# Filtered graph convolution, then signed tanh graph attention, with residual layer norms

A Trainium2 kernel in raw Bass, and a series of changes to it. Each change is traced through the code, then its result is given.

The kernel makes four passes of adjacency products over eight row blocks of 512, sixteen tiles a block, and a last pass whose tiles are multiplied by the tanh of scores. SP loads tiles into the seven slots of `ring`, while two tiles a block stay in `kept`; ACT rounds each tile into `high`, DVE (Pool for steps 5 and 11 of pass 3) writes the remainder into `low`, and PE accumulates three products per half tile into `acc`, or into `score` for blocks 6 and 7 of pass 1. The epilogue of each finished block, but for the last block of the last pass, is spread over the steps of the next block by the dictionaries `AHEAD` and `CLOSE`, and passes through `out_t`, `small`, `rows` and `small2`. In pass 3 and the last pass Pool computes the inverse deviation, and in pass 3 also the residual sum. Counted semaphores order the engines, most of them awaited at a value computed from pass, block and step.

## The inputs

The reference program's inputs, by name, type and shape:

~~~text
x: float32 [4096, 128]
adj: float32 [4096, 4096]
L0_gnn_W1: float32 [128, 128]
L0_gnn_f1: float32 [4096]
L0_gnn_W2: float32 [128, 128]
L0_gnn_f2: float32 [4096]
L1_gnn_W1: float32 [128, 128]
L1_gnn_W2: float32 [128, 128]
L1_gnn_Wf: float32 [128, 128]
~~~

## The kernel

This version passes the check below.

~~~python
import numpy as np
import concourse.bass as bass
import concourse.mybir as mybir
F32 = mybir.dt.float32
F32R = mybir.dt.float32r
ALU = mybir.AluOpType
ACT = mybir.ActivationFunctionType
P = 128
N = 4096
D = 128
IB = 512
NI = N // IB
RC = IB // P
TC = 2
TW = TC * IB
NT = N // (TC * P)
KEPT = 2
NS = NT - KEPT
LEAD = 3
RING = 7
SPLITS = 4
TANHS = 4
POOL_PASS = 3
POOL_STEPS = (5, 11)
LAST = 4
SHORT = 6
NSHORT = NT // 2
EPS = 1e-5
def build(nc, adj, x_rows, x_cols, weights, filters, identity, out):
    base = nc.sbuf_base
    place = [(base + 31) // 32 * 32]
    def sb(name, free, dtype, at=None):
        if at is None:
            at = place[0]
            place[0] += -(-free * 4 // 32) * 32
        return nc.alloc_sbuf_tensor_at(name, [P, free], dtype, offset=at), at
    v = [[None, None], [None, None]]
    v[0][0], _ = sb("v_even_high", N, F32R)
    v[0][1], _ = sb("v_even_low", N, F32R)
    v[1][0], odd_at = sb("v_odd_high", N, F32R)
    v[1][1], odd_low_at = sb("v_odd_low", N, F32R)
    x_t, _ = sb("x_t", N, F32, odd_at)
    tanh_tiles, _ = sb("tanh_tiles", TANHS * TW, F32, odd_at)
    late_tiles, _ = sb("late_tiles", KEPT * TW, F32, odd_low_at)
    kept, kept_at = sb("kept", NI * KEPT * TW, F32)
    kept_r, _ = sb("kept_r", NI * KEPT * TW, F32R, kept_at)
    KB = KEPT * TW
    H4_HIGH, H4_LOW, H3, RESIDUAL = 0, IB, 2 * IB, 3 * IB
    ring, _ = sb("ring", RING * TW, F32)
    high, _ = sb("high", SPLITS * TW, F32R)
    low, _ = sb("low", SPLITS * TW, F32R)
    h3_high, _ = sb("h3_high", 2 * IB, F32R)
    h3_low, _ = sb("h3_low", 2 * IB, F32R)
    out_t, _ = sb("out_t", IB, F32)
    rows, _ = sb("rows", IB, F32)
    x1_t, _ = sb("x1_t", IB, F32)
    w, _ = sb("w", 5 * D, F32)
    filt, _ = sb("filt", 2 * NI * RC, F32)
    ident, _ = sb("ident", P, F32)
    stats, _ = sb("stats", RC * 6, F32)
    moments, _ = sb("moments", RC * 2, F32)
    variance, _ = sb("variance", RC, F32)
    rstd, _ = sb("rstd", RC, F32)
    power, _ = sb("power", RC, F32)
    minus, _ = sb("minus", RC, F32)
    shift, _ = sb("shift", RC, F32)
    assert place[0] <= nc.sbuf_usable_end, (place[0], nc.sbuf_usable_end)
    acc = nc.alloc_psum_tensor("acc", [P, 2 * IB], F32)
    score = nc.alloc_psum_tensor("score", [P, 2 * TW], F32)
    small = nc.alloc_psum_tensor("small", [P, IB], F32)
    small2 = nc.alloc_psum_tensor("small2", [P, IB], F32)
    sem = {}
    for name in (
        "weights_loaded", "late_loaded", "x_loaded", "stored",
        "tile_used", "rows_ready", "x1t_ready", "h34_ready", "score_ready",
        "high_ready", "out_t_ready", "v_high_ready", "x1t_copied", "h3_copied", "h4_high_ready",
        "h3_high_ready", "tanh_ready", "norm_ready",
        "low_ready", "rows_taken", "v_low_ready", "stats_ready", "stats_seen", "moments_ready", "variance_ready",
        "h4_low_ready", "signed_ready", "last_norm_ready",
        "power_ready", "pool_low_ready", "rstd_ready", "partial_ready", "residual_ready", "h3_low_ready", "shift_ready", "minus_ready",
    ):
        sem[name] = nc.alloc_semaphore(name)
    ring_loaded = [nc.alloc_semaphore(f"ring_loaded{s}") for s in range(RING)]
    xt_loaded = [nc.alloc_semaphore(f"xt_loaded{g}") for g in range(NI)]
    def tile_at(n, short=False):
        if short:
            return KEPT + RING + n if n < NSHORT - 1 else KEPT - 1
        return KEPT + n if n < NS else n - NS
    EARLY_STEPS = tuple(n for n in range(NT) if tile_at(n) not in [tile_at(k, True) for k in range(NSHORT)])
    EARLY_GROUPS = max(tile_at(n) for n in EARLY_STEPS) * TC // RC + 1
    def tile_in(n, block, short=False):
        if n < (NSHORT - 1 if short else NS):
            return ring[:, (n % RING) * TW:(n % RING + 1) * TW]
        return kept[:, bass.ds(block * KB + tile_at(n, short) * TW, TW)]
    def tile_in_last(t):
        if t < NS:
            return ring[:, (t % RING) * TW:(t % RING + 1) * TW]
        return late_tiles[:, (t - NS) * TW:(t - NS + 1) * TW]
    def split_slot(buffer, t):
        return buffer[:, (t % SPLITS) * TW:(t % SPLITS + 1) * TW]
    def tanh_slot(t):
        return tanh_tiles[:, (t % TANHS) * TW:(t % TANHS + 1) * TW]
    def bank(block):
        return acc[:, bass.ds((block % 2) * IB, IB)]
    def early_bank(block):
        return score[:, bass.ds(block * IB - SHORT * IB, IB)]
    def group(buffer, g):
        return buffer[:, bass.ds(g * IB, IB)]
    def kept_part(buffer, block, part):
        return buffer[:, bass.ds(block * KB + part, IB)]
    def chunk(c):
        return slice(c * D, (c + 1) * D)
    def weight(k):
        return w[:, k * D:(k + 1) * D]
    W1, W2, W3, W4, WF = range(5)
    def tiles_before(q, I, short=False):
        if short:
            return I * NSHORT + (NI * NT + SHORT * (NT - NSHORT))
        return I * NT + (q * NI * NT - (NI - SHORT) * (NT - NSHORT) * (q > 1))
    def wait_tile_loaded(eng, q, I, n, short=False):
        if short:
            fills = I + (NI * 2 + SHORT + 1)
        else:
            fills = I * 2 + (q * NI * 2 - (NI - SHORT) * (q > 1) + n // RING + 1)
        eng.wait_ge(ring_loaded[n % RING], fills * 16)
    def pool_steps(q):
        return POOL_STEPS if q == POOL_PASS else ()
    def wait_low(eng, q, I, n, short=False):
        if n < 0 and not short:
            I, n = I - 1, n + NT
            if isinstance(I, int) and I < 0:
                q, I = q - 1, NI - 1
        helped = pool_steps(q)
        if n in helped:
            eng.wait_ge(sem["pool_low_ready"], I * len(helped) + (helped.index(n) + 1))
        else:
            if short:
                before = tiles_before(q, I, True)
            else:
                before = I * (NT - len(helped)) + (tiles_before(q, 0) - NI * len(POOL_STEPS) * (q > POOL_PASS))
            eng.wait_ge(sem["low_ready"], before + (n + 1 - sum(k <= n for k in helped)))
    AHEAD = dict(evacuate=3, transpose=1, take=5, split=6, split_low=7, add=4, stats=5, moments=6,
                 norm=8, transpose2=7, x1t=10, project=9, project_out=12, project2=11, h4_low=13,
                 hf=14, hf_low=15)
    CLOSE = dict(evacuate=1, transpose=2, add=4, stats=5, moments=6, norm=9, transpose2=9, x1t=10,
                 project=10, project_out=11, project2=11, h4_low=11, hf=12, hf_low=12)
    FIRST_GROUP = tile_at(0) * TC // RC
    H3_SPLIT = 10
    block = nc.Block()
    block.__enter__()
    @block.sync
    def _(sp):
        def load_tile(row, n, tile):
            nc.sync.dma_start(ring[:, (n % RING) * TW:(n % RING + 1) * TW],
                              adj[bass.ds((row * NT + tile) * P, P), :]).then_inc(ring_loaded[n % RING], 16)
        def wait_slot(q, I, n, short=False):
            if short:
                wait_low(sp, q, I, n - NSHORT, True)
            elif q == 2 and isinstance(I, int) and n < RING:
                wait_low(sp, 1, NI - 1, n, True)
            else:
                wait_low(sp, q, I, n - RING if n >= RING else n - RING - KEPT)
        def load_pair(buffer, offset, row, tile):
            dst = buffer[:, bass.ds(offset, KB)].rearrange("p (t n) -> p t n", t=KEPT)
            src = adj[bass.ds((row * NT + tile) * P, KEPT * P), :].rearrange("(t p) n -> p t n", p=P)
            nc.sync.dma_start(dst, src).then_inc(sem["late_loaded"], 16)
        def load_x(I):
            nc.sync.dma_start(kept_part(kept, I, RESIDUAL),
                              x_rows[bass.ds(I * P, P), :]).then_inc(sem["x_loaded"], 16)
        def store_rows(J):
            sp.wait_ge(sem["norm_ready"], NI + J + 1)
            nc.sync.dma_start(out[bass.ds(J * P, P), :], rows[:, :]).then_inc(sem["stored"], 16)
        sp.sem_inc(sem["stored"], 16)
        nc.sync.dma_start(w[:, :], weights[:, :]).then_inc(sem["weights_loaded"], 16)
        nc.sync.dma_start(filt[:, :], filters[:, :]).then_inc(sem["weights_loaded"], 16)
        nc.sync.dma_start(ident[:, :], identity[:, :]).then_inc(sem["weights_loaded"], 16)
        def load_x_t(g):
            nc.sync.dma_start(x_t[:, g * IB:(g + 1) * IB],
                              x_cols[:, g * IB:(g + 1) * IB]).then_inc(xt_loaded[g], 16)
        load_x_t(FIRST_GROUP)
        for n in range(NS):
            if n >= RING:
                wait_slot(0, 0, n)
            load_tile(0, n, tile_at(n))
            if n + 1 < NI:
                load_x_t((FIRST_GROUP + n + 1) % NI)
            if n == RING:
                load_pair(kept, 0, 0, 0)
        with sp.Fori(1, NI) as I:
            for n in range(NS):
                wait_slot(0, I, n)
                load_tile(I, n, tile_at(n))
                if n == RING:
                    sp.wait_ge(sem["late_loaded"], I * 16)
                    load_pair(kept, I * KB, I, 0)
        for q in range(1, LAST):
            for n in range(NS):
                wait_slot(q, 0, n)
                load_tile(0, n, tile_at(n))
            with sp.Fori(1, SHORT if q == 1 else NI) as I:
                for n in range(NS):
                    wait_slot(q, I, n)
                    load_tile(I, n, tile_at(n))
                    if q == 3 and n == RING:
                        wait_low(sp, 3, I, -1)
                        load_x(I - 1)
            if q == 1:
                with sp.Fori(SHORT, NI) as I:
                    for n in range(NSHORT - 1):
                        wait_slot(q, I, n, True)
                        load_tile(I, n, tile_at(n, True))
        for n in range(NS):
            if n >= RING:
                sp.wait_ge(sem["signed_ready"], n - RING + 1)
            else:
                wait_slot(LAST, 0, n)
            load_tile(0, n, n)
            if n == RING:
                wait_low(sp, LAST, 0, -1)
                load_x(NI - 1)
            if n == RING + 1:
                sp.wait_ge(sem["tile_used"], tiles_before(LAST, 0))
                load_pair(late_tiles, 0, 0, NS)
        with sp.Fori(1, NI) as I:
            for n in range(NS):
                sp.wait_ge(sem["signed_ready"],
                           I * NT + (n - RING + 1 if n >= RING else n - RING + 1 - KEPT))
                load_tile(I, n, n)
                if n == RING + 1:
                    sp.wait_ge(sem["signed_ready"], I * NT)
                    load_pair(late_tiles, 0, I, NS)
                if n == NS - 2:
                    store_rows(I - 1)
        sp.wait_ge(sem["last_norm_ready"], 1)
        nc.sync.dma_start(out[(NI - 1) * P:NI * P, :], rows[:, :]).then_inc(sem["stored"], 16)
        sp.wait_ge(sem["stored"], (NI + 1) * 16)
    @block.tensor
    def _(pe):
        def project_x(k):
            g = (FIRST_GROUP + k) % NI
            pe.wait_ge(xt_loaded[g], 16)
            if k:
                pe.wait_ge(sem["v_low_ready"], k)
            for c in range(RC):
                last = nc.tensor.matmul(small[:, chunk(c)], lhsT=x_t[:, g * IB + c * P:g * IB + (c + 1) * P],
                                        rhs=weight(W1), start=True, stop=True)
            last.then_inc(sem["rows_ready"], 1)
        def add_tile(operand, total, n, tile, begin, end):
            for c in range(TC):
                J = tile * TC + c
                v_high, v_low = (v[operand][half][:, J * D:(J + 1) * D] for half in (0, 1))
                a_high, a_low = (split_slot(buf, n)[:, c * IB:(c + 1) * IB] for buf in (high, low))
                nc.tensor.matmul(total, lhsT=v_high, rhs=a_high, start=begin and c == 0, stop=False)
                nc.tensor.matmul(total, lhsT=v_high, rhs=a_low, start=False, stop=False)
                last = nc.tensor.matmul(total, lhsT=v_low, rhs=a_high, start=False,
                                        stop=end and c == TC - 1)
            return last
        def product(q, I, n):
            wait_low(pe, q, I, n)
            tile = n if q == LAST else tile_at(n)
            last = add_tile(q % 2, bank(I), n, tile, n == 0, n == NT - 1)
            last.then_inc(sem["tile_used"], 1)
        def product_and_early(I, n):
            wait_low(pe, 0, I, n)
            last = add_tile(0, bank(I), n, tile_at(n), n == 0, n == NT - 1)
            if n in EARLY_STEPS:
                last = add_tile(1, early_bank(I), n, tile_at(n), n == 0, False)
            last.then_inc(sem["tile_used"], 1)
        def short_product(I, n):
            wait_low(pe, 1, I, n, True)
            last = add_tile(1, early_bank(I), n, tile_at(n, True), False, n == NSHORT - 1)
            last.then_inc(sem["tile_used"], 1)
        def transposed_rows(q, J):
            pe.wait_ge(sem["out_t_ready"], J + (q * NI + 1))
            if q < LAST:
                pe.wait_ge(sem["rows_taken"], J + NI * (q + 1))
            if q == 3:
                if not (isinstance(J, int) and J == 0):
                    pe.wait_ge(sem["v_low_ready"], J + NI * LAST)
            if q == LAST:
                pe.wait_ge(sem["rows_taken"], J + NI * (q + 1))
                pe.wait_ge(sem["v_low_ready"], NI * (LAST + 1))
            for c in range(RC):
                if q == 1:
                    last = nc.tensor.matmul(small[:, chunk(c)], lhsT=out_t[:, c * P:(c + 1) * P],
                                            rhs=weight(W2), start=True, stop=True)
                else:
                    last = nc.tensor.transpose(small[:, chunk(c)], out_t[:, c * P:(c + 1) * P], ident[:, :])
            last.then_inc(sem["rows_ready"], 1)
        def transposed_x1(J):
            pe.wait_ge(sem["norm_ready"], J + 1)
            for c in range(RC):
                last = nc.tensor.transpose(small2[:, c * P:(c + 1) * P], rows[:, chunk(c)], ident[:, :])
            last.then_inc(sem["x1t_ready"], 1)
        def scores_operands(J):
            pe.wait_ge(sem["x1t_copied"], J + 1)
            nc.tensor.matmul(small[:, :], lhsT=weight(W3), rhs=x1_t[:, :], start=True, stop=True)
            nc.tensor.matmul(small2[:, :], lhsT=weight(W4), rhs=x1_t[:, :],
                             start=True, stop=True).then_inc(sem["h34_ready"], 1)
        def value_rows(J):
            pe.wait_ge(sem["h3_copied"], J + 1)
            for c in range(RC):
                last = nc.tensor.matmul(small[:, chunk(c)], lhsT=x1_t[:, c * P:(c + 1) * P],
                                        rhs=weight(WF), start=True, stop=True)
            last.then_inc(sem["rows_ready"], 1)
        def epilogue(q, J, t, at):
            if t == at["transpose"]:
                transposed_rows(q, J)
            if q == 3 and t == at["transpose2"]:
                transposed_x1(J)
            if q == 3 and t == at["project"]:
                scores_operands(J)
            if q == 3 and t == at["project2"]:
                value_rows(J)
        def scores(I, t):
            if not (isinstance(I, int) and I == 0 and t < 2):
                pe.wait_ge(sem["tanh_ready"], I * NT + (t - 1))
            for c in range(TC):
                J = t * TC + c
                g, r = J // RC, J % RC
                at = g * KB + r * P
                h4_high = kept_r[:, at + H4_HIGH:at + H4_HIGH + P]
                h4_low = kept_r[:, at + H4_LOW:at + H4_LOW + P]
                z = score[:, (t % 2) * TW + c * IB:(t % 2) * TW + (c + 1) * IB]
                b_high, b_low = (buf[:, bass.ds((I % 2) * IB, IB)] for buf in (h3_high, h3_low))
                nc.tensor.matmul(z, lhsT=h4_high, rhs=b_high, start=True, stop=False)
                nc.tensor.matmul(z, lhsT=h4_high, rhs=b_low, start=False, stop=False)
                last = nc.tensor.matmul(z, lhsT=h4_low, rhs=b_high, start=False, stop=True)
            last.then_inc(sem["score_ready"], 1)
        pe.wait_ge(sem["weights_loaded"], 3 * 16)
        project_x(0)
        for n in range(NT):
            if n % TC == 0:
                if n // TC + 1 < NI:
                    project_x(n // TC + 1)
                pe.wait_ge(sem["v_low_ready"], n // TC + 1)
            product(0, 0, n)
        with pe.Fori(0, SHORT - 1) as J:
            for n in range(NT):
                product(0, J + 1, n)
                epilogue(0, J, n, AHEAD)
        pe.wait_ge(sem["v_low_ready"], NI + EARLY_GROUPS)
        with pe.Fori(SHORT - 1, NI - 1) as J:
            for n in range(NT):
                product_and_early(J + 1, n)
                epilogue(0, J, n, AHEAD)
        for q in range(1, LAST):
            for n in range(NT):
                if n < NS and n % TC == 0:
                    pe.wait_ge(sem["v_low_ready"], q * NI + FIRST_GROUP + n // TC + 1)
                product(q, 0, n)
                epilogue(q - 1, NI - 1, n, AHEAD)
            with pe.Fori(0, (SHORT if q == 1 else NI) - 1) as J:
                for n in range(NT):
                    product(q, J + 1, n)
                    epilogue(q, J, n, AHEAD)
            if q == 1:
                with pe.Fori(SHORT - 1, NI - 1) as J:
                    for n in range(NSHORT):
                        short_product(J + 1, n)
                        epilogue(q, J, n, AHEAD)
        pe.wait_ge(sem["h3_low_ready"], 1)
        for t in range(LEAD):
            scores(0, t)
        for t in range(NT - LEAD):
            if (t + LEAD) % TC == 0:
                pe.wait_ge(sem["h4_low_ready"], (t + LEAD) // TC + 1)
            scores(0, t + LEAD)
            if t % TC == 0:
                pe.wait_ge(sem["v_low_ready"], LAST * NI + t // TC + 1)
            product(LAST, 0, t)
            epilogue(3, NI - 1, t, CLOSE)
        with pe.Fori(0, NI - 1) as J:
            pe.wait_ge(sem["h3_low_ready"], J + 2)
            pe.wait_ge(sem["v_low_ready"], (LAST + 1) * NI)
            for t in range(LEAD):
                scores(J + 1, t)
                product(LAST, J, NT - LEAD + t)
            for t in range(NT - LEAD):
                scores(J + 1, t + LEAD)
                product(LAST, J + 1, t)
                epilogue(LAST, J, t, CLOSE)
        for t in range(NT - LEAD, NT):
            product(LAST, NI - 1, t)
        transposed_rows(LAST, NI - 1)
    @block.scalar
    def _(act):
        def split_high(q, I, n, short=False):
            if q == LAST:
                act.wait_ge(sem["signed_ready"], I * NT + (n + 1))
                src = tanh_slot(n)
            else:
                if n < (NSHORT - 1 if short else NS):
                    wait_tile_loaded(act, q, I, n, short)
                elif q == 0 and n == NS:
                    act.wait_ge(sem["late_loaded"], (I + 1) * 16)
                src = tile_in(n, I, short)
            if not (q == 0 and isinstance(I, int) and n < SPLITS):
                act.wait_ge(sem["tile_used"],
                            tiles_before(q, I, short) + (n + 1 - SPLITS))
            nc.scalar.copy(split_slot(high, n), src).then_inc(sem["high_ready"], 1)
        def tanh_of(I, t):
            act.wait_ge(sem["score_ready"], I * NT + (t + 1))
            if not (isinstance(I, int) and I == 0 and t < TANHS):
                wait_low(act, LAST, I, t - TANHS)
            nc.scalar.activation(tanh_slot(t), score[:, (t % 2) * TW:(t % 2 + 1) * TW], ACT.Tanh,
                                 scale=-0.5).then_inc(sem["tanh_ready"], 1)
        def evacuate(q, J, short=False):
            act.wait_ge(sem["tile_used"], tiles_before(q, J, short) + (NSHORT if short else NT))
            if not (q == 0 and isinstance(J, int) and J == 0):
                act.wait_ge(sem["rows_ready"],
                            {3: J * 2 + (NI + q * NI), LAST: J + (NI + q * NI + NI)}.get(q, J + (NI + q * NI)))
            func = ACT.Relu if q == 1 else ACT.Copy
            nc.scalar.activation(out_t[:, :], early_bank(J) if short else bank(J), func).then_inc(sem["out_t_ready"], 1)
        def operand_high(q, J):
            if q == 1:
                act.wait_ge(sem["rows_ready"], J + (NI + q * NI + 1))
                src = small[:, :]
            else:
                act.wait_ge(sem["rows_taken"], J + (NI + q * NI + 1))
                src = rows[:, :]
            nc.scalar.copy(group(v[(q + 1) % 2][0], J), src).then_inc(sem["v_high_ready"], 1)
        def norm(q, J):
            n = J + (NI if q == LAST else 0)
            act.wait_ge(sem["shift_ready"], n + 1)
            for c in range(RC):
                last = nc.scalar.activation(rows[:, chunk(c)], rows[:, chunk(c)], ACT.Identity,
                                            bias=shift[:, c:c + 1], scale=rstd[:, c:c + 1])
            last.then_inc(sem["norm_ready"], 1)
        def copy_x1t(J):
            act.wait_ge(sem["x1t_ready"], J + 1)
            nc.scalar.copy(x1_t[:, :], small2[:, :]).then_inc(sem["x1t_copied"], 1)
        def copy_h34(J):
            act.wait_ge(sem["h34_ready"], J + 1)
            nc.scalar.copy(kept_part(kept, J, H3), small[:, :]).then_inc(sem["h3_copied"], 1)
            nc.scalar.copy(kept_part(kept_r, J, H4_HIGH), small2[:, :]).then_inc(sem["h4_high_ready"], 1)
        def hf_high(J):
            act.wait_ge(sem["rows_ready"], (J + 1) * 2 + LAST * NI)
            nc.scalar.copy(group(v[0][0], J), small[:, :]).then_inc(sem["v_high_ready"], 1)
        def h3_split(I, parity):
            nc.scalar.copy(h3_high[:, bass.ds(parity * IB, IB)],
                           kept_part(kept, I, H3)).then_inc(sem["h3_high_ready"], 1)
        def epilogue(q, J, t, at, short=False):
            if t == at["evacuate"]:
                evacuate(q, J, short)
            if q < 3 and t == (at["take"] if q == 1 else at["split"]):
                operand_high(q, J)
            if q >= 3 and t == at["norm"]:
                norm(q, J)
            if q == 3 and t == at["x1t"]:
                copy_x1t(J)
            if q == 3 and t == at["project_out"]:
                copy_h34(J)
            if q == 3 and t == at["hf"]:
                hf_high(J)
        for n in range(NT):
            if n % TC == 0:
                k = n // TC
                act.wait_ge(sem["rows_ready"], k + 1)
                nc.scalar.copy(group(v[0][0], (FIRST_GROUP + k) % NI), small[:, :]).then_inc(
                    sem["v_high_ready"], 1)
            split_high(0, 0, n)
        for q in range(LAST):
            if q:
                for n in range(NT):
                    split_high(q, 0, n)
                    epilogue(q - 1, NI - 1, n, AHEAD, q == 2)
            with act.Fori(0, (SHORT if q == 1 else NI) - 1) as J:
                for n in range(NT):
                    split_high(q, J + 1, n)
                    epilogue(q, J, n, AHEAD)
            if q == 1:
                for J in range(SHORT - 1, NI - 1):
                    for n in range(NSHORT):
                        split_high(q, J + 1, n, True)
                        epilogue(q, J, n, AHEAD, J >= SHORT)
        act.wait_ge(sem["h3_copied"], 1)
        h3_split(0, 0)
        act.wait_ge(sem["tile_used"], tiles_before(LAST, 0))
        tanh_of(0, 0)
        for t in range(NT - 1):
            tanh_of(0, t + 1)
            split_high(LAST, 0, t)
            epilogue(3, NI - 1, t, CLOSE)
            if t == H3_SPLIT:
                act.wait_ge(sem["h3_copied"], 2)
                h3_split(1, 1)
        with act.Fori(0, NI - 1) as J:
            tanh_of(J + 1, 0)
            split_high(LAST, J, NT - 1)
            for t in range(NT - 1):
                tanh_of(J + 1, t + 1)
                split_high(LAST, J + 1, t)
                epilogue(LAST, J, t, CLOSE)
                if t == H3_SPLIT:
                    h3_split((J + 2) % NI, J % 2)
        split_high(LAST, NI - 1, NT - 1)
        evacuate(LAST, NI - 1)
    @block.vector
    def _(dve):
        def split_low(q, I, n, short=False):
            if n in pool_steps(q):
                return
            dve.wait_ge(sem["high_ready"], tiles_before(q, I, short) + (n + 1))
            src = tanh_slot(n) if q == LAST else tile_in(n, I, short)
            nc.vector.tensor_tensor(split_slot(low, n), src, split_slot(high, n),
                                    ALU.subtract).then_inc(sem["low_ready"], 1)
        def signed(I, t):
            if t < NS:
                wait_tile_loaded(dve, LAST, I, t)
            elif t == NS:
                dve.wait_ge(sem["late_loaded"], (I + (NI + 1)) * 16)
            dve.wait_ge(sem["tanh_ready"], I * NT + (t + 1))
            nc.vector.tensor_tensor(tanh_slot(t), tanh_slot(t), tile_in_last(t),
                                    ALU.mult).then_inc(sem["signed_ready"], 1)
        def scale_rows(q, J):
            dve.wait_ge(sem["rows_ready"], J + (NI + q * NI + 1))
            if not (q == 0 and isinstance(J, int) and J == 0):
                dve.wait_ge(sem["v_high_ready"], J + NI * (q + 1))
            f = filt[:, bass.ds(J * RC + (q // 2) * NI * RC, RC)]
            nc.vector.tensor_tensor(rows[:, :].rearrange("p (c d) -> p c d", c=RC),
                                    small[:, :].rearrange("p (c d) -> p c d", c=RC),
                                    f.rearrange("p (c o) -> p c o", o=1).to_broadcast([P, RC, D]),
                                    ALU.mult).then_inc(sem["rows_taken"], 1)
        def operand_low(q, J):
            dve.wait_ge(sem["v_high_ready"], J + (NI * (q + 1) + 1))
            if q in (0, 2):
                dve.wait_ge(sem["rows_taken"], J + (NI + q * NI + 1))
            src = small if q in (1, 3) else rows
            last = nc.vector.tensor_tensor(group(v[(q + 1) % 2][1], J), src[:, :],
                                           group(v[(q + 1) % 2][0], J), ALU.subtract)
            last.then_inc(sem["v_low_ready"], 1)
            if q == 1:
                dve.wait_ge(sem["v_low_ready"], J + (NI * (q + 1) + 1))
                dve.sem_inc(sem["rows_taken"], 1)
        def add_residual(q, J):
            if q == LAST:
                dve.wait_ge(sem["rows_ready"], J + (NI + q * NI + NI + 1))
                dve.wait_ge(sem["residual_ready"], NI + 1)
                dve.wait_ge(sem["stored"], (J + 1) * 16)
            else:
                dve.wait_ge(sem["rows_ready"], J * 2 + (NI + q * NI + 1))
                dve.wait_ge(sem["x_loaded"], (J + 1) * 16)
                dve.wait_ge(sem["residual_ready"], J + 1)
            nc.vector.tensor_tensor(rows[:, :], small[:, :], kept_part(kept, J, RESIDUAL),
                                    ALU.add).then_inc(sem["rows_taken"], 1)
        def row_stats(q, J):
            dve.wait_ge(sem["rows_taken"], J + (NI + q * NI + 1))
            for c in range(RC):
                last = nc.vector.bn_stats(stats[:, c * 6:(c + 1) * 6], rows[:, chunk(c)])
            last.then_inc(sem["stats_ready"], 1)
        def row_moments(q, J):
            n = J + (NI if q == LAST else 0)
            dve.wait_ge(sem["stats_ready"], n + 1)
            dve.sem_inc(sem["stats_seen"], 1)
            for c in range(RC):
                last = nc.vector.bn_aggr(moments[:, c * 2:(c + 1) * 2], stats[:, c * 6:(c + 1) * 6])
            last.then_inc(sem["moments_ready"], 1)
            dve.wait_ge(sem["moments_ready"], n + 1)
            nc.vector.tensor_scalar(variance[:, :].rearrange("p (c o) -> p c o", o=1),
                                    moments[:, :].rearrange("p (c o) -> p c o", o=2)[:, :, 1:2],
                                    EPS, None, ALU.add).then_inc(sem["variance_ready"], 1)
        def norm_last():
            dve.wait_ge(sem["rstd_ready"], 2 * NI)
            for c in range(RC):
                last = nc.vector.tensor_scalar(rows[:, chunk(c)], rows[:, chunk(c)],
                                               moments[:, c * 2:c * 2 + 1], rstd[:, c:c + 1],
                                               ALU.subtract, ALU.mult)
            last.then_inc(sem["last_norm_ready"], 1)
        def h4_low(J):
            dve.wait_ge(sem["h4_high_ready"], J + 1)
            nc.vector.tensor_tensor(kept_part(kept_r, J, H4_LOW), small2[:, :],
                                    kept_part(kept_r, J, H4_HIGH),
                                    ALU.subtract).then_inc(sem["h4_low_ready"], 1)
        def epilogue(q, J, t, at):
            if q in (0, 2) and t == at["take"]:
                scale_rows(q, J)
            if q in (0, 2) and t == at["split_low"]:
                operand_low(q, J)
            if q == 1 and t == at["split"]:
                operand_low(q, J)
            if q >= 3 and t == at["add"]:
                add_residual(q, J)
            if q >= 3 and t == at["stats"]:
                row_stats(q, J)
            if q >= 3 and t == at["moments"]:
                row_moments(q, J)
            if q == 3 and t == at["h4_low"]:
                h4_low(J)
            if q == 3 and t == at["hf_low"]:
                operand_low(q, J)
        for n in range(NT):
            if n % TC == 0:
                k = n // TC
                g = (FIRST_GROUP + k) % NI
                dve.wait_ge(sem["v_high_ready"], k + 1)
                nc.vector.tensor_tensor(group(v[0][1], g), small[:, :], group(v[0][0], g),
                                        ALU.subtract).then_inc(sem["v_low_ready"], 1)
            split_low(0, 0, n)
        dve.wait_ge(sem["v_low_ready"], NI)
        dve.sem_inc(sem["rows_taken"], NI)
        for q in range(LAST):
            if q:
                for n in range(NT):
                    split_low(q, 0, n)
                    epilogue(q - 1, NI - 1, n, AHEAD)
            with dve.Fori(0, (SHORT if q == 1 else NI) - 1) as J:
                for n in range(NT):
                    split_low(q, J + 1, n)
                    epilogue(q, J, n, AHEAD)
            if q == 1:
                with dve.Fori(SHORT - 1, NI - 1) as J:
                    for n in range(NSHORT):
                        split_low(q, J + 1, n, True)
                        epilogue(q, J, n, AHEAD)
        signed(0, 0)
        for t in range(NT - 1):
            signed(0, t + 1)
            split_low(LAST, 0, t)
            epilogue(3, NI - 1, t, CLOSE)
        with dve.Fori(0, NI - 1) as J:
            signed(J + 1, 0)
            split_low(LAST, J, NT - 1)
            for t in range(NT - 1):
                signed(J + 1, t + 1)
                split_low(LAST, J + 1, t)
                epilogue(LAST, J, t, CLOSE)
        split_low(LAST, NI - 1, NT - 1)
        add_residual(LAST, NI - 1)
        row_stats(LAST, NI - 1)
        row_moments(LAST, NI - 1)
        norm_last()
    @block.gpsimd
    def _(pool):
        def split_low(q, I, n):
            pool.wait_ge(sem["high_ready"], tiles_before(q, I) + (n + 1))
            nc.gpsimd.tensor_tensor(split_slot(low, n), tile_in(n, I), split_slot(high, n),
                                    ALU.subtract).then_inc(sem["pool_low_ready"], 1)
        def inverse_deviation(n):
            pool.wait_ge(sem["variance_ready"], n)
            nc.gpsimd.tensor_tensor(rstd[:, :], variance[:, :], power[:, :],
                                    ALU.pow).then_inc(sem["rstd_ready"], 1)
        def minus_mean():
            means = moments[:, :].rearrange("p (c o) -> p c o", o=2)[:, :, 0:1]
            nc.gpsimd.tensor_tensor(shift[:, :].rearrange("p (c o) -> p c o", o=1), means,
                                    minus[:, :].rearrange("p (c o) -> p c o", o=1),
                                    ALU.mult).then_inc(sem["minus_ready"], 1)
        def shift_of(n):
            inverse_deviation(n)
            minus_mean()
            pool.wait_ge(sem["rstd_ready"], n)
            pool.wait_ge(sem["minus_ready"], n)
            nc.gpsimd.tensor_tensor(shift[:, :], shift[:, :], rstd[:, :],
                                    ALU.mult).then_inc(sem["shift_ready"], 1)
        def h3_split(I, parity, count):
            pool.wait_ge(sem["h3_high_ready"], count)
            nc.gpsimd.tensor_tensor(h3_low[:, bass.ds(parity * IB, IB)], kept_part(kept, I, H3),
                                    h3_high[:, bass.ds(parity * IB, IB)],
                                    ALU.subtract).then_inc(sem["h3_low_ready"], 1)
        def residual(J):
            pool.wait_ge(sem["v_low_ready"], J + (LAST * NI + 1))
            place = kept_part(kept, J, RESIDUAL)
            nc.gpsimd.tensor_tensor(place, rows[:, :], group(v[0][0], J),
                                    ALU.add).then_inc(sem["partial_ready"], 1)
            pool.wait_ge(sem["partial_ready"], J + 1)
            nc.gpsimd.tensor_tensor(place, place, group(v[0][1], J),
                                    ALU.add).then_inc(sem["residual_ready"], 1)
        nc.gpsimd.memset(power[:, :], -0.5).then_inc(sem["power_ready"], 1)
        nc.gpsimd.memset(minus[:, :], -1.0).then_inc(sem["power_ready"], 1)
        pool.wait_ge(sem["power_ready"], 2)
        pool.sem_inc(sem["residual_ready"], 1)
        for n in POOL_STEPS:
            split_low(3, 0, n)
        with pool.Fori(0, NI - 1) as J:
            split_low(3, J + 1, POOL_STEPS[0])
            shift_of(J + 1)
            split_low(3, J + 1, POOL_STEPS[1])
            residual(J)
        h3_split(0, 0, 1)
        shift_of(NI)
        h3_split(1, 1, 2)
        residual(NI - 1)
        with pool.Fori(0, NI - 1) as J:
            shift_of(J + (NI + 1))
            h3_split((J + 2) % NI, J % 2, J + 3)
        inverse_deviation(2 * NI)
    block.__exit__(None, None, None)
def kernel(x, adj, L0_gnn_W1, L0_gnn_f1, L0_gnn_W2, L0_gnn_f2, L1_gnn_W1, L1_gnn_W2, L1_gnn_Wf):
    import concourse.bacc as bacc
    from concourse.bass_utils import run_bass_kernel_spmd
    x, adj = np.asarray(x), np.asarray(adj)
    tiles = adj.reshape(NI, IB, NT, TC, P).transpose(0, 2, 4, 3, 1).reshape(NI * NT * P, TW)
    arrays = {
        "adj": tiles,
        "x_rows": x.reshape(NI, RC, P, D).transpose(0, 2, 1, 3).reshape(NI * P, IB),
        "x_cols": x.T,
        "weights": np.concatenate([np.asarray(L0_gnn_W1), np.asarray(L0_gnn_W2), np.asarray(L1_gnn_W1).T,
                                   np.asarray(L1_gnn_W2).T, np.asarray(L1_gnn_Wf).T], axis=1),
        "filters": np.concatenate([np.asarray(f).reshape(N // P, P).T for f in (L0_gnn_f1, L0_gnn_f2)], axis=1),
        "identity": np.eye(P, dtype=np.float32),
    }
    arrays = {k: np.ascontiguousarray(a) for k, a in arrays.items()}
    nc = bacc.Bacc("TRN2", target_bir_lowering=False, num_devices=1)
    handles = {k: nc.dram_tensor(k, a.shape, F32, kind="ExternalInput").ap() for k, a in arrays.items()}
    out = nc.dram_tensor("out", (NI * P, IB), F32, kind="ExternalOutput").ap()
    build(nc, handles["adj"], handles["x_rows"], handles["x_cols"], handles["weights"],
          handles["filters"], handles["identity"], out)
    result = run_bass_kernel_spmd(nc, [arrays], core_ids=[0])
    got = result.results[0]["out"]
    return got.reshape(NI, P, RC, D).transpose(0, 2, 1, 3).reshape(N, D)
~~~

## The check

Each version is built for the chip and then run in the instruction-level simulator with its race detector on. The run must end, and the outputs must be finite and agree with the reference within bounds. A version can fail by a data race (a PSUM bank conflict among them), a semaphore race, a deadlock, NaN or inf, wrong values, a read of memory that it has not written, or a refusal by the build. The simulator fills memory that was never written with NaN and refuses most reads of bytes that still belong to an earlier tile.

## Change 1, to the kernel above

~~~diff
--- before.py
+++ after.py
@@ -144,6 +144,8 @@
                  hf=14, hf_low=15)
     CLOSE = dict(evacuate=1, transpose=2, add=4, stats=5, moments=6, norm=9, transpose2=9, x1t=10,
                  project=10, project_out=11, project2=11, h4_low=11, hf=12, hf_low=12)
+    FIRST = dict(evacuate=-1, transpose=-1, add=-1, stats=0, moments=0, norm=2, transpose2=3, x1t=4,
+                 project=4, project_out=5, project2=6, h4_low=6, hf=7, hf_low=7)
     FIRST_GROUP = tile_at(0) * TC // RC
     H3_SPLIT = 10
     block = nc.Block()
@@ -215,7 +217,7 @@
             else:
                 wait_slot(LAST, 0, n)
             load_tile(0, n, n)
-            if n == RING:
+            if n == RING - 1:
                 wait_low(sp, LAST, 0, -1)
                 load_x(NI - 1)
             if n == RING + 1:
@@ -362,6 +364,8 @@
         pe.wait_ge(sem["h3_low_ready"], 1)
         for t in range(LEAD):
             scores(0, t)
+            if t == 0:
+                epilogue(3, NI - 1, -1, FIRST)
         for t in range(NT - LEAD):
             if (t + LEAD) % TC == 0:
                 pe.wait_ge(sem["h4_low_ready"], (t + LEAD) // TC + 1)
@@ -369,7 +373,7 @@
             if t % TC == 0:
                 pe.wait_ge(sem["v_low_ready"], LAST * NI + t // TC + 1)
             product(LAST, 0, t)
-            epilogue(3, NI - 1, t, CLOSE)
+            epilogue(3, NI - 1, t, FIRST)
         with pe.Fori(0, NI - 1) as J:
             pe.wait_ge(sem["h3_low_ready"], J + 2)
             pe.wait_ge(sem["v_low_ready"], (LAST + 1) * NI)
@@ -477,11 +481,12 @@
         act.wait_ge(sem["h3_copied"], 1)
         h3_split(0, 0)
         act.wait_ge(sem["tile_used"], tiles_before(LAST, 0))
+        epilogue(3, NI - 1, -1, FIRST)
         tanh_of(0, 0)
         for t in range(NT - 1):
             tanh_of(0, t + 1)
             split_high(LAST, 0, t)
-            epilogue(3, NI - 1, t, CLOSE)
+            epilogue(3, NI - 1, t, FIRST)
             if t == H3_SPLIT:
                 act.wait_ge(sem["h3_copied"], 2)
                 h3_split(1, 1)
@@ -613,11 +618,12 @@
                     for n in range(NSHORT):
                         split_low(q, J + 1, n, True)
                         epilogue(q, J, n, AHEAD)
+        epilogue(3, NI - 1, -1, FIRST)
         signed(0, 0)
         for t in range(NT - 1):
             signed(0, t + 1)
             split_low(LAST, 0, t)
-            epilogue(3, NI - 1, t, CLOSE)
+            epilogue(3, NI - 1, t, FIRST)
         with dve.Fori(0, NI - 1) as J:
             signed(J + 1, 0)
             split_low(LAST, J, NT - 1)
@@ -671,12 +677,16 @@
         pool.sem_inc(sem["residual_ready"], 1)
         for n in POOL_STEPS:
             split_low(3, 0, n)
-        with pool.Fori(0, NI - 1) as J:
+        with pool.Fori(0, NI - 2) as J:
             split_low(3, J + 1, POOL_STEPS[0])
             shift_of(J + 1)
             split_low(3, J + 1, POOL_STEPS[1])
             residual(J)
+        split_low(3, NI - 1, POOL_STEPS[0])
+        shift_of(NI - 1)
+        split_low(3, NI - 1, POOL_STEPS[1])
         h3_split(0, 0, 1)
+        residual(NI - 2)
         shift_of(NI)
         h3_split(1, 1, 2)
         residual(NI - 1)
~~~

The change runs the last block's third-pass epilogue on an earlier schedule `FIRST` starting at step -1, issues `load_x(NI - 1)` one tile sooner, and peels the Pool loop's last iteration, placing `residual(NI - 2)` after `h3_split(0, 0, 1)`. Two things are to be checked: whether `add_residual` before `signed(0, 0)` waits only on increments reachable without `signed_ready`, and whether `FIRST` orders PE, ACT and DVE without a cycle.

`add_residual(3, 7)` at step -1 waits for `rows_ready` 47, `x_loaded` 128 and `residual_ready` 8. The first comes from PE after `scores(0, 0)`, which needs `h3_low_ready` 1, and after `out_t_ready` 32, which ACT's `evacuate` gives ahead of `tanh_of(0, 0)`. For the second, SP's tile loads 0 to 6 wait on the splits of steps 7 to 13 of block 7, and `load_x(7)` on step 15. The third is 1 + 6 + `residual(6)`, which needs `v_low_ready` 39 from DVE's step 15. None needs `signed_ready`.

After that the chain is DVE moments 0, Pool, ACT `norm` 2, PE `transpose2` 3, ACT `x1t` 4, PE `project` 4, ACT `project_out` 5, PE `project2` 6 with DVE `h4_low` 6, ACT `hf` 7, DVE `hf_low` 7. Where two steps are equal, ACT's part needs only PE's earlier step, and ACT's and DVE's splits precede their epilogues.

With `LEAD` 3, `tanh_of(0, t + 1)` uses scores that PE made at step t - 2. PE needs `h4_low_ready` 8 at step 11 and `v_low_ready` 40 after step 12, ahead of the product of step 13, both later than their producers. `add_residual(3, 7)` overwrites `rows` after `residual_ready` 8, so after `residual(6)` has read it. No cycle exists.

Verdict: it passes the check.

Result: the version passed the check.

## Change 2, on top of change 1

~~~diff
--- before.py
+++ after.py
@@ -677,16 +677,12 @@
         pool.sem_inc(sem["residual_ready"], 1)
         for n in POOL_STEPS:
             split_low(3, 0, n)
-        with pool.Fori(0, NI - 2) as J:
+        with pool.Fori(0, NI - 1) as J:
             split_low(3, J + 1, POOL_STEPS[0])
             shift_of(J + 1)
             split_low(3, J + 1, POOL_STEPS[1])
             residual(J)
-        split_low(3, NI - 1, POOL_STEPS[0])
-        shift_of(NI - 1)
-        split_low(3, NI - 1, POOL_STEPS[1])
         h3_split(0, 0, 1)
-        residual(NI - 2)
         shift_of(NI)
         h3_split(1, 1, 2)
         residual(NI - 1)
~~~

The change folds the peeled last Pool iteration back into `pool.Fori(0, NI - 1)`, so `residual(NI - 2)` precedes `h3_split(0, 0, 1)` again, while the `FIRST` schedule stays. Two things are to be checked: whether the `v_low_ready` value `residual(NI - 2)` awaits is reached without `h3_low_ready`, and whether `residual_ready` reaches the count that `add_residual` at step -1 awaits without a cycle through Pool.

`residual(6)` waits for `v_low_ready` 6 + 33 = 39. DVE gives that count in `operand_low(3, 6)` at `AHEAD` step 15 of block 7, on `v_high_ready` 39 from `hf_high(6)` at step 14, which reads what PE's `value_rows(6)` wrote at step 11. The splits up to step 15 need PE's product of step 11, hence `pool_low_ready` 16; the last loop trip issues both of its `split_low` calls before `residual(J)`. PE first waits on `h3_low_ready` after its last product of pass 3, so none of this depends on it.

`residual_ready` starts at 1 and the seven trips J = 0 to 6 bring it to 8, the value `add_residual(3, 7)` awaits at step -1. DVE has already issued step 15 by then, so Pool's wait is met from behind.

DVE also awaits `rows_ready` 47. Pool runs `h3_split(0, 0, 1)` next, on `h3_high_ready` 1, which ACT gives right after its pass-3 loop. PE then does `scores(0, 0)` and, with ACT's `evacuate` done, `transposed_rows(3, 7)`. Every link ends in earlier work, so no circle passes through Pool.

Verdict: it passes the check.

Result: the version passed the check.

## Change 3, on top of change 1

~~~diff
--- before.py
+++ after.py
@@ -217,7 +217,7 @@
             else:
                 wait_slot(LAST, 0, n)
             load_tile(0, n, n)
-            if n == RING - 1:
+            if n == RING:
                 wait_low(sp, LAST, 0, -1)
                 load_x(NI - 1)
             if n == RING + 1:
~~~

The change moves `load_x(NI - 1)` in the last pass from after the tile load at `n == RING - 1` to after the one at `n == RING`, leaving the `FIRST` schedule as it is. Two things are to be checked: whether the `signed_ready` wait ahead of that load can be met before DVE's `add_residual` needs `x_loaded`, and whether the `RESIDUAL` part of `kept` is free when the load lands.

DVE's program calls `epilogue(3, NI - 1, -1, FIRST)` before `signed(0, 0)`. At step -1 that is `add_residual(3, 7)`, which waits for `x_loaded` at 8 * 16 = 128. Pass 3 issued `load_x(0)` to `load_x(6)`, so the count stands at 112 and only `load_x(7)` can complete it.

SP now reaches `load_x(7)` after `load_tile(0, 7, 7)`. For n = 7 the line ahead is `sp.wait_ge(sem["signed_ready"], n - RING + 1)`, a wait for 1. `signed_ready` is incremented only by `signed`, whose first call stands behind DVE's blocked `add_residual`; it is 0. The Trainium skill's page "DMA: Bandwidth & Descriptors" states that semaphore waits happen on the issuing sequencer before dispatch, so the x load is never issued. SP waits for DVE and DVE waits for SP.

The `RESIDUAL` columns of block 7 are no obstacle: their last readers are the splits of step 15 of pass 3, counted by `low_ready` 480, which DVE reaches before step -1. The circle of `x_loaded` and `signed_ready` alone stops the run, with ACT also held at `split_high(LAST, 0, 0)` for `signed_ready` 1.

Verdict: it deadlocks.

Result: the version deadlocked.

~~~text
DeadlockException: Deadlock detected!
simulate(): machine quiescent with 19 timeline(s) still parked — deadlock:
  Core 0: SP waits for DVE, DVE waits for SP.
  The program has branches, so an instruction said to be still to come may never run.
  Core 0: SP is stuck at I-1057 (DMACopy, kernel.py:156): signed_ready (Sem126) is 0 and must be >= 1. DVE I-5333 (TensorTensor, kernel.py:519) would add 1, but comes 3 instructions after I-5329, where DVE is stuck; 31 more instructions would add to it.
  Core 0: DVE is stuck at I-5329 (EventSemaphore, just before kernel.py
~~~

## Change 4, to the kernel above

~~~diff
--- before.py
+++ after.py
@@ -671,7 +671,7 @@
         pool.sem_inc(sem["residual_ready"], 1)
         for n in POOL_STEPS:
             split_low(3, 0, n)
-        with pool.Fori(0, NI - 1) as J:
+        with pool.Fori(0, NI - 2) as J:
             split_low(3, J + 1, POOL_STEPS[0])
             shift_of(J + 1)
             split_low(3, J + 1, POOL_STEPS[1])
~~~

The change shortens the Pool loop of the third pass from `NI - 1` to `NI - 2` iterations and leaves the calls before and after it as they were. Two things are to be checked: whether `pool_low_ready` reaches the count that `wait_low` demands for the `POOL_STEPS` of every block, and whether `shift_ready` and `residual_ready` reach the values that `norm` and `add_residual` await.

Before the loop Pool splits steps 5 and 11 of block 0, and six trips J = 0 to 5 serve blocks 1 to 6, so `pool_low_ready` ends at 2 + 12 = 14. For `product(3, 7, 5)` PE's `wait_low` asks 7 * 2 + 1 = 15. DVE's `split_low` returns at once for these steps, so only Pool could supply it. PE stops with `tile_used` at 485.

The loop leaves `shift_ready` at 6. ACT still does `split_high(3, 7, 8)`, which needs `tile_used` 480 + 9 - 4 = 485, and then `norm(3, 6)` at step 8 waits for 7. `residual_ready` is 1 + 6 = 7, just what `add_residual(3, 6)` awaits, so that count is met. DVE halts at step 9, needing `high_ready` 490 where ACT has given 489.

Pool has gone on to `h3_split(0, 0, 1)`, which waits for `h3_high_ready` 1. ACT increments that only after its pass-3 loop. Pool waits for ACT, ACT waits for Pool's `shift_ready`, PE waits for Pool's `pool_low_ready`, and DVE waits for ACT. The circle is closed.

Verdict: it deadlocks.

Result: the version deadlocked.

~~~text
DeadlockException: Deadlock detected!
simulate(): machine quiescent with 25 timeline(s) still parked — deadlock:
  core 0 I-2729: parked on DeviceAcquire { device: Engine { engine: PE, component: WAIT_STAGE }, role: OTHER, parts: DeviceParts { mask: 65535, mode: 0 } }
  core 0 I-2729: parked on SemWait { wait: SyncWait { sync_type: semaphore, id: 129, ant_name: Some("pool_low_ready"), wait_mode: sem_ge_reg, wait_value: None, wait_reg: Some("PE_tmp_2726") }, receive_overhead_ns: 29 }
  core 0 I-2730: parked on DeviceAcquire { device: Engine { engine: PE, component: WAIT_STAGE }, role: OTHER, parts: DeviceParts { mask: 65535, mode: 0 } }
  core 0 I-2731: parked on DeviceAcquire { device: Engine { engine: PE, component: WAIT_STAGE }, role: OTHER, parts: DeviceParts { mask: 65535, mode: 0 } }
[cut]
~~~
